# A change to a kernel

A Trainium2 kernel in raw Bass. Each change is traced through the code before it is run; then its result is given, and at the end why.

## The inputs

From the reference program:

~~~python
kernel_name = 'mk_xattn_seq_d4_seqx_r4_b0dc74'
~~~

The reference program's inputs, by name, type and shape:

~~~text
x: float32 [4, 512, 512]
ctx_2048: float32 [4, 1024, 512]
mask_BxS2_bf1: bool [4, 1024]
L0_xattn_ln1_w: float32 [512]
L0_xattn_ln1_b: float32 [512]
L0_xattn_ln2_w: float32 [512]
L0_xattn_ln2_b: float32 [512]
L0_xattn_maa_x: float32 [512]
L0_xattn_maa_w1: float32 [512, 160]
L0_xattn_maa_w2: float32 [5, 32, 512]
L0_xattn_maa_stack: float32 [5, 512]
L0_xattn_time_decay: float32 [512]
L0_xattn_decay_w1: float32 [512, 64]
L0_xattn_decay_w2: float32 [64, 512]
L0_xattn_faaaa: float32 [32, 16]
L0_xattn_Wr: float32 [512, 512]
L0_xattn_Wk: float32 [512, 512]
L0_xattn_Wv: float32 [512, 512]
L0_xattn_Wg: float32 [512, 512]
L0_xattn_Wo: float32 [512, 512]
L0_xattn_gn_w: float32 [512]
L0_xattn_gn_b: float32 [512]
L0_xattn_ffn_maa_k: float32 [512]
L0_xattn_ffn_maa_r: float32 [512]
L0_xattn_ffn_Wk: float32 [512, 512]
L0_xattn_ffn_Wr: float32 [512, 512]
L0_xattn_ffn_Wv: float32 [512, 512]
L1_xattn_ln1_w: float32 [512]
L1_xattn_ln1_b: float32 [512]
L1_xattn_ln2_w: float32 [512]
L1_xattn_ln2_b: float32 [512]
L1_xattn_maa_x: float32 [512]
L1_xattn_maa_w1: float32 [512, 160]
L1_xattn_maa_w2: float32 [5, 32, 512]
L1_xattn_maa_stack: float32 [1, 5, 512]
L1_xattn_time_decay: float32 [512]
L1_xattn_td_w1: float32 [512, 64]
L1_xattn_td_w2: float32 [64, 512]
L1_xattn_u: float32 [32, 16, 1]
L1_xattn_Wr: float32 [512, 512]
L1_xattn_Wk: float32 [512, 512]
L1_xattn_Wv: float32 [512, 512]
L1_xattn_Wg: float32 [512, 512]
L1_xattn_Wo: float32 [512, 512]
L1_xattn_gn_w: float32 [512]
L1_xattn_gn_b: float32 [512]
L1_xattn_ffn_maa_k: float32 [512]
L1_xattn_ffn_maa_r: float32 [512]
L1_xattn_Wfk: float32 [512, 512]
L1_xattn_Wfr: float32 [512, 512]
L1_xattn_Wfv: float32 [512, 512]
L2_xattn_ln1_w: float32 [512]
L2_xattn_ln1_b: float32 [512]
L2_xattn_ln2_w: float32 [512]
L2_xattn_ln2_b: float32 [512]
L2_xattn_maa_x: float32 [512]
L2_xattn_maa_w1: float32 [512, 160]
L2_xattn_maa_w2: float32 [5, 32, 512]
L2_xattn_maa_stack: float32 [1, 5, 512]
L2_xattn_time_decay: float32 [512]
L2_xattn_td_w1: float32 [512, 64]
L2_xattn_td_w2: float32 [64, 512]
L2_xattn_u: float32 [32, 16, 1]
L2_xattn_Wr: float32 [512, 512]
L2_xattn_Wk: float32 [512, 512]
L2_xattn_Wv: float32 [512, 512]
L2_xattn_Wg: float32 [512, 512]
L2_xattn_Wo: float32 [512, 512]
L2_xattn_gn_w: float32 [512]
L2_xattn_gn_b: float32 [512]
L2_xattn_ffn_maa_k: float32 [512]
L2_xattn_ffn_maa_r: float32 [512]
L2_xattn_Wfk: float32 [512, 512]
L2_xattn_Wfr: float32 [512, 512]
L2_xattn_Wfv: float32 [512, 512]
L3_xattn_Wq: float32 [512, 512]
L3_xattn_Wk: float32 [512, 512]
L3_xattn_Wv: float32 [512, 512]
L3_xattn_Wo: float32 [512, 512]
L3_xattn_ln_gamma: float32 [512]
L3_xattn_ln_beta: float32 [512]
L3_xattn_gate: float32 [1]
~~~

## The kernel

This version passes the check below. Parts that the changes do not touch are left out, as marked.

~~~python
from contextlib import ExitStack
import numpy as np
import concourse.bass as bass
from concourse import mybir
F32 = mybir.dt.float32
F32R = mybir.dt.float32r
U8 = mybir.dt.uint8
ALU = mybir.AluOpType
ACT = mybir.ActivationFunctionType
AX_X = mybir.AxisListType.X
P = 128
LAYERS = 3
B, T, E, H = 4, 512, 512, 32
S = E // H
KT = E // P
CHUNKS = 2
TC = T // CHUNKS
COLS = B * TC
HALF = COLS // 2
HB = B // 2
DM, DD = 32, 64
STREAMS = 5
EPS = 1e-5
JH = 8
STEPS = S + 1
AH = 16
AD = E // AH
SK = 1024
ST = SK // P
TT = T // P
HPT = P // AD
SCALE = AD ** -0.5
SQ = SK // 4
# ... lines 34 to 36 left out
SLOT = KT * E
WK, WV, WR, WG, WO, WFR, WFK, WFV = range(8)
NW = 8
NSLOT = 2
SLOT_LOADS = NW // NSLOT
ORDER = ["k", "v", "r", "w", "g"]
FAN = {"k": 0, "w": 1, "v": 2, "r": 3, "g": 4}
M_MIX, M_ACC, M_MEAN1, M_RSTD1, M_WFV, M_CHUNK = 0, 40, (48, 49, 50, 51), (55, 57), 68, 76
M_WO, M_MEAN2, M_RSTD2 = (52, 53, 54, 56, 58, 61, 62, 64), (59, 60, 65, 66), (63, 67)
J_W1, J_PROJ, J_GSUM, J_GVAR, J_VAR1, J_WFK, J_CHUNK = 0, 4, 48, 49, (50, 51), 62, 70
J_VAR2, J_WFR = (52, 54), (53, 55, 56, 57, 58, 59, 60, 61)
MIX_AHEAD = 12
G_STEPS = (0, 0, 0, 4, 8, 12, 16, 20)
G_OUT = (0, 1, 2, 4, 8, 12, 15, 19)
RING = 4
GQ = 4
J_AT = {"k": J_PROJ, "v": J_PROJ + 8, "r": J_PROJ + 16, "td": J_PROJ + 24, "w": J_PROJ + 28, "g": J_PROJ + 36}
CONSTS = 5
X_STORED = 16 * (1 + 2 * LAYERS * CHUNKS)
UNITS = KT * TT
Q_PART, K_PART = (0, 0, 1, 1), (0, 1, 0, 1)
A_VAR, A_T, A_PER = 0, 1, 1 + HPT * UNITS
A_HEAD = HPT * UNITS
def projected(step):
    j, part = step // TT, step % TT
    tiles = [("k", j + 1, part)] if part < 2 and j + 1 < KT else []
    return tiles + ([("q", j + 2)] if part == 1 and j + 2 < KT else [])
D_ORDER = [("mean", 0), ("mean", 1), ("q", 0), ("q", 1), ("rstd", 0), ("rstd", 1), ("k", 0, 0), ("k", 0, 1)] + [("v", st) for st in range(ST)]
for _step in range(UNITS + 2):
    D_ORDER += [("out", _step - 2)] if _step >= 2 else []
    D_ORDER += [("t", _step - 1, h) for h in range(HPT)] if 1 <= _step <= UNITS else []
    D_ORDER += projected(_step)
D_ORDER += [("wo", m) for m in range(KT)]
D_AT = {tile: n for n, tile in enumerate(D_ORDER)}
D_PER = len(D_ORDER)
class Count:
    def __init__(self, sem, per, credit=0):
        self.sem, self.per, self.credit, self.n = sem, per, credit, 0
    def inc(self, instruction, by=1):
        self.n += by
        instruction.then_inc(self.sem, by)
    def at(self, turn, n):
        return turn * self.per + (n + self.credit)
    def close(self):
        assert self.n == self.per, (self.sem, self.n, self.per)
def build(nc, a):
    ctx = ExitStack()
    with ctx:
        mem = ctx.enter_context(nc.sbuf_tensor("mem", [P, 4096 * 6], F32))
        psum = ctx.enter_context(nc.psum_tensor("psum", [P, 8, 512], F32))
        def sb(name, shape, dt=F32):
            return ctx.enter_context(nc.sbuf_tensor(name, shape, dt))
        def sem(name):
            return ctx.enter_context(nc.semaphore(name))
        def view(at, pattern=None, size=None, **dims):
            v = mem[:, at:at + size] if at < 4096 * 6 else mem2[:, at - 4096 * 6:at - 4096 * 6 + size]
            return v.rearrange(pattern, **dims) if pattern else v
# ... lines 94 to 109 left out
        with nc.sbuf_tensor("mem2", [P, 22840], F32) as mem2:
            pass
        side = ctx.enter_context(nc.sbuf_tensor("side", [P, 3 * 4096], F32))
        rest = ctx.enter_context(nc.sbuf_tensor("rest", [P, 22840 - 3 * 4096], F32))
        x = view(0, "p (k b t) -> p k b t", 4096, k=KT, b=B)
        hm = {s: view(4096 + 4096 * n, "p (i t) -> p i t", 4096, i=S) for n, s in enumerate("krwvg")}
        rr = view(4096 * 2, "p (m c) -> p m c", 4096, m=KT)
        x_new = view(4096 * 2, "p (k b t) -> p k b t", 4096, k=KT, b=B)
        kk = view(4096 * 1, "p (m c) -> p m c", 4096, m=KT)
        th_a = view(4096 * 5, None, COLS)
        th_b = view(4096 * 5 + COLS, None, COLS)
        tdh = view(4096 * 5 + 2 * COLS, None, COLS)
        xl = view(4096 * 3, "p (k b t) -> p k b t", 4096, k=KT, b=B)
        xl_sq = view(4096 * 1, "p (k b t) -> p k b t", 4096, k=KT, b=B)
        A = 4096 * 6
# ... lines 125 to 127 left out
        ROW = JH * (TC + 1)
        kv_flat = [view(A + ROW * n, None, ROW) for n in range(4)]
        s_flat = view(A + 8224, None, ROW)
        wt_flat = [view(A + at, None, ROW) for at in (10280, 16688)]
        kv = [t.rearrange("p (j t) -> p j t", j=JH) for t in kv_flat]
        s_ext = s_flat.rearrange("p (j t) -> p j t", j=JH)
        wt = [t.rearrange("p (j t) -> p j t", j=JH) for t in wt_flat]
        kr2 = view(A + 16688, "p (i t) -> p i t", JH * TC, i=JH)
        ruk = view(A + 16432, None, TC)
        ruk2 = view(4096 * 5 + 3 * COLS, "p (n t) -> p n t", 2 * TC, n=2)
        std = [ruk, view(A + 16688, None, TC)]
        att = hm["v"]
        gd = view(A, "p (j t) -> p j t", 4096, j=S)
        gsq = view(A + 4096, "p (j t) -> p j t", 4096, j=S)
        ogc = view(A + 4096, "p (k b t) -> p k b t", 4096, k=KT, b=B)
        gsum = view(A + 12336, None, TC)
        gstd = view(A + 12336 + TC, None, TC)
        R = A + 18744
        ring = [view(R + SLOT * n, None, SLOT) for n in range(NSLOT)]
        def par(at, n=0):
            return pars[:, at + n:at + n + 1]
        def par1(at, n=0):
            return pars1[:, at + n:at + n + 1]
        def bank_m(n):
            return psum[:, n % RING, :]
        def bank_j(n):
            return psum[:, RING + n % RING, :]
# ... lines 155 to 166 left out
        m_free = Count(sem("m_free"), M_CHUNK, RING)
        j_full = Count(sem("j_full"), J_CHUNK, J_CHUNK)
        j_free = Count(sem("j_free"), J_CHUNK, RING)
        layer_set = sem("layer_set")
# ... lines 171 to 177 left out
        lmix_ready = Count(sem("lmix_ready"), 2)
        mix_ready = Count(sem("mix_ready"), 2 * STREAMS)
        w_ready = Count(sem("w_ready"), 8)
        ruk_step = Count(sem("ruk_step"), 7)
# ... lines 182 to 193 left out
        first_m_full = Count(sem("first_m_full"), 6)
        first_m_free = Count(sem("first_m_free"), 6, RING)
        first_j_full = Count(sem("first_j_full"), 2)
        first_j_free = Count(sem("first_j_free"), 2, RING)
        first_sq = Count(sem("first_sq"), 2)
        first_rstd = Count(sem("first_rstd"), 2)
        first_xn = Count(sem("first_xn"), 2 * (KT - 1))
        first_xa = Count(sem("first_xa"), 2 * KT)
        first_sx = Count(sem("first_sx"), 2 * KT)
        j_end = {s: J_AT["td"] + 4 if s == "w" else J_AT[s] + 8 for s in ORDER}
        used_by = [(j_full, J_AT["k"] + 8), (j_full, J_AT["v"] + 8), (j_full, J_AT["r"] + 8), (j_full, J_AT["g"] + 8),
                   (m_full, M_WO[-1] + 1), (j_full, J_WFR[-1] + 1), (j_full, J_WFK + 8), (m_full, M_WFV + 8)]
        class Norm:
            def __init__(self, turn, m, j, halves, channels, tiles, halves0, channels0, src, diff, squares):
                self.turn, self.src, self.diff, self.squares = turn, src, diff, squares
                self.m_full, self.m_free = m
                self.j_full, self.j_free = j
                self.sq, self.rstd = halves
                self.xn, self.xa, self.sx = channels
                self.mean, self.spread, self.var = tiles
                self.halves0, self.channels0 = halves0, channels0
            def half_at(self, n):
                return self.halves0 + n + 1
            def channel_at(self, n, k):
                return self.channels0 + KT * n + k + 1
            def xn_at(self, n, k):
                return self.halves0 * (KT - 1) + (KT - 1) * n + k + 1
        def norm1(it):
            return Norm(it, (m_full, m_free), (j_full, j_free), (sq_ready, rstd_ready), (xn_ready, xa_ready, sx_ready), (M_MEAN1, M_RSTD1, J_VAR1),
                        0, 2 * KT, xl, xl, xl_sq)
        def norm2(it):
            return Norm(it, (m_full, m_free), (j_full, j_free), (sq_ready, rstd_ready), (xn_ready, xa_ready, sx_ready), (M_MEAN2, M_RSTD2, J_VAR2),
                        2, 0, x, mix[0], mix[1])
        def norm_first():
            return Norm(0, (first_m_full, first_m_free), (first_j_full, first_j_free), (first_sq, first_rstd), (first_xn, first_xa, first_sx),
                        ((0, 1, 2, 3), (4, 5), (0, 1)), 0, 0, xl, xl, xl_sq)
# ... lines 230 to 275 left out
        def bank_a(n):
            return psum[:, 4 + n % 2, :]
        def bank_d(n):
            return psum[:, 6 + n % 2, :]
        def banks_s(n):
            return psum[:, 2 * (n % 2):2 * (n % 2) + 2, :]
        part_order = [tile for tile in D_ORDER if tile[0] in "kq"]
        def part(tile, n):
            if tile[0] == "k":
                return k_part[n][:, tile[2] * 512:tile[2] * 512 + 512]
            return q_part[tile[1] % 2][n]
        def sides(b, e):
            return b * (16 * 2 * HPT * HPT * (KT // 2)) + 16 * 2 * HPT * HPT * (e // 2 + 1)
        def half(t, n):
            return t[:, :, HB * n:HB * n + HB, :]
        def half2(t, n):
            return half(t, n).rearrange("p k b t -> p k (b t)")
        def over(t, n):
            return t.rearrange("p (o c) -> p o c", o=1).broadcast_to((P, n, t.shape[1]))
        def kv_free(engine, it, step):
            if step >= 4:
                jh, n = (step - 4) // STEPS, (step - 4) % STEPS
                if n == S:
                    engine.wait_ge(m_full.sem, m_full.at(it, M_ACC + RING * jh + RING))
                else:
                    engine.wait_ge(acc_done.sem, acc_done.at(it, jh * S + n + 1))
        block = ctx.enter_context(nc.Block())
        @block.sync
        def _(sp):
# ... lines 305 to 307 left out
            def x_half(to, chunk, n):
                return to[chunk].rearrange("p (k b t) -> p k b t", k=KT, b=B)[:, :, HB * n:HB * n + HB, :]
# ... lines 310 to 316 left out
            def load_context(b):
                sp.dma_start(an.rearrange("p k s -> p (k s)"), a["ctx"][bass.ds(b, 1), :, :].rearrange("o p n -> (o p) n")).then_inc(cx_loaded, 16)
            def load_mask(b):
                sp.dma_start(mask_u, a["mask"][bass.ds(b, 1), :].broadcast_to((P, SK))).then_inc(mask_loaded, 16)
            def layer_traffic(layer, last):
                after = None if last else sp.snap(layer + 1)
                for chunk in range(CHUNKS):
                    it = layer * CHUNKS + chunk if last else sp.snap(layer * CHUNKS + chunk)
                    def load_weight(n):
                        tiles, end = used_by[n - NSLOT] if n >= NSLOT else used_by[n - NSLOT + NW]
                        sp.wait_ge(tiles.sem, tiles.at(it, end if n >= NSLOT else end - tiles.per))
                        src = a["big"][layer, n] if last else a["big"][bass.ds(layer, 1), n, :, :].rearrange("o p n -> (o p) n")
                        sp.dma_start(ring[n % NSLOT], src).then_inc(slot_loaded[n % NSLOT], 16)
                    if chunk == CHUNKS - 1:
                        sp.wait_ge(lmix_ready.sem, lmix_ready.at(it, 2))
                        if last:
                            sp.sem_inc(pars1_loaded, 16)
                        else:
                            sp.dma_start(pars1[:], a["pars1"][bass.ds(after, 1), :, :].rearrange("o p n -> (o p) n")).then_inc(pars1_loaded, 16)
                    for n in range(WO + 1):
                        load_weight(n)
                        if n == WG and chunk == CHUNKS - 1 and not last:
                            sp.wait_ge(j_full.sem, j_full.at(it, J_AT["w"] + 8))
                            sp.dma_start(small[:], a["small"][bass.ds(after, 1), :, :].rearrange("o p n -> (o p) n")).then_inc(small_loaded, 16)
                    load_weight(WFR)
                    sp.wait_ge(scan_set.sem, scan_set.at(it, 2 * S))
                    for n in range(2):
                        sp.dma_start(half(xl, n), x_half(a["xs"], 1 - chunk, n)).then_inc(xl_loaded[n], 16)
                    for n in range(GQ):
                        sp.wait_ge(og_ready.sem, og_ready.at(it, n + 1))
                        j = slice(S // GQ * n, S // GQ * (n + 1))
                        sp.dma_start(a["og"][:, j, :], att[:, j, :]).then_inc(og_stored, 16)
                    sp.wait_ge(og_stored, it * (16 * GQ) + 16 * GQ)
                    for b in range(B):
                        sp.dma_start(ogc[:, :, b, :], a["og"].rearrange("(b k h) j t -> b (h j) k t", b=B, k=KT)[b]).then_inc(og_loaded[b // HB], 16)
                    load_weight(WFK)
                    load_weight(WFV)
                    if chunk == CHUNKS - 1 and not last:
                        sp.wait_ge(fmix_ready.sem, fmix_ready.at(it, 4))
                        sp.dma_start(pars[:], a["pars"][bass.ds(after, 1), :, :].rearrange("o p n -> (o p) n")).then_inc(pars_loaded, 16)
                    if chunk == CHUNKS - 1 and last:
                        sp.wait_ge(xa_ready.sem, xa_ready.at(it, xa_ready.per))
                        sp.wait_ge(og_loaded[1], (it + 1) * (16 * HB))
                        for n in range(4):
                            sp.dma_start(at_w[n].rearrange("p k e -> p (k e)"), a["at_w"][n]).then_inc(at_loaded, 16)
                        sp.dma_start(lnp[:], a["at_ln"]).then_inc(at_loaded, 16)
# ... lines 363 to 373 left out
            def load_x(to, b, loaded):
                for c in range(CHUNKS):
                    sp.dma_start(to[:, :, c * TC:(c + 1) * TC],
                                 a["xs"][c].rearrange("p (k b t) -> p k b t", k=KT, b=B)[:, :, bass.ds(b, 1), :].rearrange("p k o t -> p k (o t)")).then_inc(loaded, 16)
# ... lines 378 to 380 left out
            def side_by_side(b, e):
                sp.wait_ge(d_free.sem, d_free.at(b, D_AT["k", e, 1] + 1))
                for g in range(HPT):
                    for h in range(HPT):
                        to, of = slice(AD * g, AD * g + AD), slice(AD * h, AD * h + AD)
                        sp.dma_start(k_side[e % 2][to, h, :], k_part[K_PART[g]][of, :]).then_inc(side_loaded[e % 2], 16)
                        sp.dma_start(q_side[e % 2][to, h, :], q_part[e % 2][Q_PART[g]][of, :]).then_inc(side_loaded[e % 2], 16)
# ... lines 388 to 407 left out
        def _(pe):
# ... lines 409 to 412 left out
            def norm_tile(norm, n):
                pe.wait_ge(norm.m_free.sem, norm.m_free.at(norm.turn, n + 1 - RING))
                return bank_m(n)
            def means(norm, n):
                for b in range(HB * n, HB * n + HB):
                    t = norm_tile(norm, norm.mean[b])
                    for k in range(KT):
                        last = mm(t[:, 0:TC], ones[:], norm.src[:, k, b, :], start=k == 0, stop=k == KT - 1)
                    norm.m_full.inc(last)
            def variances(norm, n):
                pe.wait_ge(norm.sq.sem, norm.sq.at(norm.turn, norm.half_at(n)))
                pe.wait_ge(norm.j_free.sem, norm.j_free.at(norm.turn, norm.var[n] + 1 - RING))
                t = bank_j(norm.var[n])
                for k in range(KT):
                    for q in range(P // H):
                        last = mm(t[H * q:H * q + H, 0:TC], ones[:, 0:H], norm.squares[:, k, HB * n + q % HB, :], start=k == 0, stop=k == KT - 1, skip_group_check=True)
                norm.j_full.inc(last)
            def spread(norm, n):
                pe.wait_ge(norm.rstd.sem, norm.rstd.at(norm.turn, norm.half_at(n)))
                t = norm_tile(norm, norm.spread[n])
                for o in range(HB):
                    last = mm(t[:, o * TC:(o + 1) * TC], pick[:, o, :], std[n], start=True, stop=True, skip_group_check=True)
                norm.m_full.inc(last)
# ... lines 436 to 443 left out
            with pe.Fori(0, LAYERS) as layer:
                with pe.Fori(0, CHUNKS) as chunk:
                    it = pe.snap(layer * CHUNKS + chunk)
                    def tile_m(n):
                        pe.wait_ge(m_free.sem, m_free.at(it, n + 1 - RING))
                        return bank_m(n)
                    def tile_j(n):
                        pe.wait_ge(j_free.sem, j_free.at(it, n + 1 - RING))
                        return bank_j(n)
                    def weight(n):
                        pe.wait_ge(slot_loaded[n % NSLOT], it * (16 * SLOT_LOADS) + 16 * (n // NSLOT + 1))
                        return ring[n % NSLOT]
                    pe.wait_ge(small_loaded, layer * 16 + 16)
                    def first_factor(n, part):
                        pe.wait_ge(lmix_ready.sem, lmix_ready.at(it, n + 1))
                        t = tile_j(J_W1 + 2 * n + part)
                        for k in range(KT):
                            last = mm(t, w1[:, k, DM * part:DM * part + P], half2(mix[1], n)[:, k, :], start=k == 0, stop=k == KT - 1)
                        j_full.inc(last)
                    def second_factor(q, n, k):
                        f = FAN[ORDER[q]]
                        if q == 0 and k == 0:
                            pe.wait_ge(j_free.sem, j_free.at(it, J_W1 + 2 * n + 2))
                        t = tile_m(M_MIX + 8 * q + 4 * n + k)
                        cols = slice(n * HALF, (n + 1) * HALF)
                        m_full.inc(mm(t, w2[:, f, P * k:P * k + P], (th_a if f < 4 else th_b)[:, cols], start=True, stop=True))
                    def second_factors(first, end):
                        for n in range(first, end):
                            second_factor(n // 8, n % 8 // KT, n % KT)
                    first_factor(0, 0)
                    first_factor(0, 1)
                    first_factor(1, 0)
                    second_factors(0, KT)
                    first_factor(1, 1)
                    second_factors(KT, MIX_AHEAD)
                    def project(q, s, pair):
                        t = tile_j(J_AT[s] + pair)
                        for o in range(2):
                            i, cols = 2 * pair + o, slice(o * TC, (o + 1) * TC)
                            if s == "w":
                                for b in range(B):
                                    last = mm(t[H * b:H * b + H, cols], td2[:, i, :], tdh[:, b * TC:(b + 1) * TC], start=True, stop=True)
                            else:
                                for k in range(KT):
                                    for b in range(B):
                                        last = mm(t[H * b:H * b + H, cols], w[:, k, i, :], mix[q % 2][:, k, b, :], start=k == 0, stop=k == KT - 1,
                                                  skip_group_check=True)
                        j_full.inc(last)
                    for q, s in enumerate(ORDER):
                        pe.wait_ge(mix_ready.sem, mix_ready.at(it, 2 * q + 2))
                        if s == "w":
                            for b in range(B):
                                t = tile_j(J_AT["td"] + b)
                                for k in range(KT):
                                    last = mm(t[:, 0:TC], td1[:, k, :], mix[q % 2][:, k, b, :], start=k == 0, stop=k == KT - 1)
                                j_full.inc(last)
                        else:
                            w = weight({"k": WK, "v": WV, "r": WR, "g": WG}[s]).rearrange("p (k i h) -> p k i h", k=KT, i=S)
                        for pair in range(S // 2 if s != "g" else 0):
                            if s == "w" and pair == 0:
                                pe.wait_ge(j_free.sem, j_free.at(it, J_AT["td"] + 4))
                            project(q, s, pair)
                            ahead = MIX_AHEAD + 8 * q + pair
                            second_factors(ahead, min(ahead + 1, 8 * STREAMS))
                    def position_sums(jh):
                        for j in range(JH * jh, JH * jh + JH):
                            if j % 2 == 0:
                                pe.wait_ge(m_free.sem, m_free.at(it, M_ACC + j // 2 + 1))
                            last = mm(bank_j(J_GSUM)[:, 0:TC], ident[:], att[:, j, :], start=j == 0, stop=j == S - 1, skip_group_check=True)
                        if jh == 1:
                            j_full.inc(last)
                    for jh in range(2):
                        tile_m(M_ACC + RING * jh + RING - 1)
                        for n in range(STEPS):
                            step = jh * STEPS + n
                            for pair in range(S // 2):
                                if G_STEPS[pair] == step:
                                    project(STREAMS - 1, "g", pair)
                            if step == 2 * STEPS - 4:
                                tile_j(J_GSUM)
                                position_sums(0)
                            pe.wait_ge(rs_ready.sem, rs_ready.at(it, step + 1))
                            for c in range(RING):
                                last = mm(bank_m(M_ACC + RING * jh + c), ident[:], kv[step % 4][:, 2 * c:2 * c + 2, 0:TC], start=n == 0, stop=n == STEPS - 1)
                                if n == STEPS - 1:
# ... lines 529 to 532 left out
                    pe.wait_ge(xl_loaded[0], it * 16 + 32)
                    means(norm, 0)
                    position_sums(1)
                    t = tile_j(J_GVAR)
                    for n in range(GQ):
                        pe.wait_ge(gn_act.sem, gn_act.at(it, n + 1))
                        for j in range(S // GQ * n, S // GQ * (n + 1)):
                            last = mm(t[:, 0:TC], ident[:], gsq[:, j, :], start=j == 0, stop=j == S - 1)
                    j_full.inc(last)
                    pe.wait_ge(xl_loaded[1], it * 16 + 32)
                    means(norm, 1)
                    wo_l = weight(WO).rearrange("p (k e) -> p k e", k=KT)
                    def output(n):
                        c, m = n // KT, n % KT
                        if m == 0:
                            pe.wait_ge(og_loaded[c], it * (16 * HB) + 16 * HB)
                        t = tile_m(M_WO[n])
                        for k in range(KT):
                            last = mm(t, wo_l[:, k, P * m:P * m + P], half2(ogc, c)[:, k, :], start=k == 0, stop=k == KT - 1)
                        m_full.inc(last)
# ... lines 553 to 598 left out
                def tile_d(n):
                    pe.wait_ge(d_free.sem, d_free.at(b, n + 1 - 2))
                    return bank_d(n)
                def tile_a(n):
                    pe.wait_ge(a_free.sem, a_free.at(b, n + 1 - 2))
                    return bank_a(n)
# ... lines 605 to 610 left out
                def project_tile(tile):
                    t = tile_d(D_AT[tile])
                    e = tile[1]
                    for k in range(KT):
                        if tile[0] == "k":
                            last = mm(t, wk[:, k, P * e:P * e + P], an[:, k, tile[2] * 512:tile[2] * 512 + 512], start=k == 0, stop=k == KT - 1)
                        else:
                            last = mm(t, wq[:, k, P * e:P * e + P], xq[:, k, :], start=k == 0, stop=k == KT - 1)
                    d_full.inc(last)
# ... lines 620 to 642 left out
                def scores(u, h):
                    e, q = u // TT, u % TT
                    if q == 0 and h == 0:
                        pe.wait_ge(side_loaded[e % 2], sides(b, e))
                    pe.wait_ge(s_free.sem, s_free.at(b, HPT * u + h + 1 - 2))
                    t = banks_s(HPT * u + h)
                    for sh in range(2):
                        last = mm(t[:, sh, :], q_side[e % 2][:, h, P * q:P * q + P].bitcast(F32R), k_side[e % 2][:, h, sh * 512:sh * 512 + 512].bitcast(F32R),
                                  start=True, stop=True)
                    s_full.inc(last)
                def transposed(u, h):
                    if h == 0:
                        pe.wait_ge(diag_ready.sem, diag_ready.at(b, u + 1))
                    for n, (t, full) in enumerate(((tile_a(A_T + HPT * u + h), a_full), (None, d_full))):
                        if n == 1:
                            t = tile_d(D_AT["t", u, h])
                        for o in range(4):
                            st = 4 * n + o
                            last = mm(t[:, P * o:P * o + P], probs[u % 2][:, h, P * st:P * st + P], diag[:, h, :], start=True, stop=True, skip_group_check=True)
                        full.inc(last)
                def weighted(u):
                    pe.wait_ge(a_free.sem, a_free.at(b, A_T + HPT * u + HPT))
                    t = tile_d(D_AT["out", u])
                    pe.wait_ge(d_free.sem, d_free.at(b, D_AT["t", u, HPT - 1] + 1))
                    e = u // TT
                    for st in range(ST):
                        for h in range(HPT):
                            last = mm(t[AD * h:AD * h + AD, 0:P], vals[:, st, (HPT * e + h) * AD:(HPT * e + h + 1) * AD], probs_t[:, st, h, :],
                                      start=st == 0, stop=st == ST - 1, skip_group_check=True)
                    d_full.inc(last)
# ... lines 673 to 691 left out
        def _(act):
# ... lines 693 to 699 left out
            def squares(norm, n):
                act.wait_ge(norm.m_free.sem, norm.m_free.at(norm.turn, norm.mean[HB * n + HB - 1] + 1))
                norm.sq.inc(f(half2(norm.squares, n), half2(norm.diff, n), ACT.Square))
            def deviations(norm, n):
                act.wait_ge(norm.j_full.sem, norm.j_full.at(norm.turn, norm.var[n] + 1))
                norm.j_free.inc(f(std[n], bank_j(norm.var[n])[:, 0:TC], ACT.Sqrt, bias=eps[:]))
            def edge(which, slot):
                return edges[:, which, bass.ds(slot, 1), :].rearrange("p s (k b o) -> p (s k) b o", k=KT, o=1)
            def affine(norm, n, scale, bias):
                for k in range(KT):
                    if k < KT - 1:
                        act.wait_ge(norm.xn.sem, norm.xn.at(norm.turn, norm.xn_at(n, k)))
                    else:
                        act.wait_ge(norm.m_free.sem, norm.m_free.at(norm.turn, norm.spread[n] + 1))
                    norm.xa.inc(f(xa[:, k, HB * n:HB * n + HB, 1:TC + 1], norm.diff[:, k, HB * n:HB * n + HB, :], ACT.Identity, scale=scale(k), bias=bias(k)))
            def keep_edge(norm, which):
                act.wait_ge(norm.xa.sem, norm.xa.at(norm.turn, norm.channel_at(1, KT - 1)))
                return f(edge(which, 1), xa[:, :, :, TC:TC + 1], ACT.Copy)
# ... lines 718 to 727 left out
            with act.Fori(0, LAYERS) as layer:
# ... lines 729 to 731 left out
                with act.Fori(0, CHUNKS) as chunk:
                    it = act.snap(layer * CHUNKS + chunk)
                    def full_j(n):
                        act.wait_ge(j_full.sem, j_full.at(it, n + 1))
                        return bank_j(n)
                    slot1 = act.snap(chunk * -1 + 1)
                    it_layer = act.snap(layer + chunk)
                    for n in range(2):
# ... lines 740 to 743 left out
                        j_free.inc(f(th_b[:, cols], t, ACT.Tanh))
                    def decay(pair):
                        act.wait_ge(j_free.sem, j_free.at(it, J_AT["w"] + pair + 1))
                        w_ready.inc(f(hm["w"][:, 2 * pair:2 * pair + 2, :], hm["w"][:, 2 * pair:2 * pair + 2, :], ACT.Exp, scale=-1.0))
                    for s in ORDER[:-1]:
# ... lines 749 to 754 left out
                        for pair in range(S // 2):
                            t = full_j(J_AT[s] + pair).rearrange("p (i t) -> p i t", i=2)
                            if s == "w":
                                for o in range(2):
                                    last = f(hm["w"][:, 2 * pair + o, :], t[:, o, :], ACT.Exp, bias=par(TDEC, 2 * pair + o))
                                j_free.inc(last)
                                if pair:
                                    decay(pair - 1)
                            else:
                                j_free.inc(f(hm[s][:, 2 * pair:2 * pair + 2, :], t, ACT.Copy))
                        if s == "w":
                            decay(S // 2 - 1)
                    def set_scan(n):
                        jh, i = n // S, n % S
                        if n == 0:
                            act.wait_ge(s_saved.sem, s_saved.at(it, 0))
                            act.wait_ge(w_ready.sem, w_ready.at(it, 8))
                            act.wait_ge(mix_ready.sem, mix_ready.at(it, 2 * STREAMS))
                            act.wait_ge(ruk_step.sem, ruk_step.at(it, 7))
                        kv_free(act, it, jh * STEPS + i)
                        f(kv[(jh * STEPS + i) % 4][:, :, 0:1], s_at[:, i, JH * jh:JH * jh + JH].rearrange("p (j o) -> p j o", o=1), ACT.Copy)
                        if n >= 2:
                            act.wait_ge(scan_ready.sem, scan_ready.at(it, n - 1))
                        scan_set.inc(f(wt[n % 2][:, :, 1:TC + 1], over(hm["w"][:, i, :], JH), ACT.Copy))
                    def collect(jh):
                        for c in range(RING):
                            act.wait_ge(m_full.sem, m_full.at(it, M_ACC + RING * jh + c + 1))
                            m_free.inc(f(att[:, JH * jh + 2 * c:JH * jh + 2 * c + 2, :].rearrange("p j t -> p (j t)"), bank_m(M_ACC + RING * jh + c), ACT.Copy))
                    set_scan(0)
                    set_scan(1)
                    for n in range(2 * S):
                        jh, i = n // S, n % S
                        act.wait_ge(scan_ready.sem, scan_ready.at(it, n + 1))
                        s_saved.inc(f(s_at[:, i, JH * jh:JH * jh + JH].rearrange("p (j o) -> p j o", o=1), s_ext[:, :, TC:TC + 1], ACT.Copy))
                        if n + 2 < 2 * S:
                            set_scan(n + 2)
                        if n in G_OUT:
                            pair = G_OUT.index(n)
                            t = full_j(J_AT["g"] + pair).rearrange("p (i t) -> p i t", i=2)
                            j_free.inc(f(hm["g"][:, 2 * pair:2 * pair + 2, :], t, ACT.Silu))
                        if n == S + 1:
                            collect(0)
                    collect(1)
                    t = full_j(J_GSUM)
                    j_free.inc(f(gsum, t[:, 0:TC], ACT.Copy, scale=-1.0 / S))
                    for n in range(GQ):
                        j = slice(S // GQ * n, S // GQ * (n + 1))
                        act.wait_ge(gn_step.sem, gn_step.at(it, n + 1))
                        gn_act.inc(f(gsq[:, j, :], gd[:, j, :], ACT.Square))
                    squares(norm1(it), 0)
                    t = full_j(J_GVAR)
                    j_free.inc(f(gstd, t[:, 0:TC], ACT.Sqrt, scale=1.0 / S, bias=eps[:]))
                    for n in range(GQ):
                        act.wait_ge(gn_step.sem, gn_step.at(it, GQ + 1 + n + 1))
                        for j in range(S // GQ * n, S // GQ * (n + 1)):
                            last = f(gd[:, j, :], gd[:, j, :], ACT.Identity, scale=par(GNW, j), bias=par(GNB, j))
                        gn_act.inc(last)
                    norm = norm1(it)
                    squares(norm, 1)
                    for n in range(2):
                        deviations(norm, n)
                    norm = norm2(it)
                    squares(norm, 0)
                    deviations(norm, 0)
                    act.wait_ge(edge_kept.sem, edge_kept.at(it, 0))
                    edge_set.inc(f(xa[:, :, :, 0:1], edge(0, chunk), ACT.Copy))
                    affine(norm, 0, lambda k: par(LN2W, k), lambda k: par(LN2B, k))
                    squares(norm, 1)
                    def feed(tiles, n, buf, fn):
                        c, m = n // KT, n % KT
                        t = full_j(tiles[n])
                        j_free.inc(f(buf[:, m, c * HALF:(c + 1) * HALF], t, fn))
                    for n in range(2 * KT):
                        if n == 1:
# ... lines 829 to 850 left out
                def full_a(n):
                    act.wait_ge(a_full.sem, a_full.at(b, n + 1))
                    return bank_a(n)
                def square(sh):
                    cols = slice(sh * 512, sh * 512 + 512)
                    act.wait_ge(d_free.sem, d_free.at(b, D_AT["mean", sh] + 1))
                    asq_ready.inc(f(asq[:, :, cols], an[:, :, cols], ACT.Square))
                def first_part(tile):
                    act.wait_ge(d_full.sem, d_full.at(b, D_AT[tile] + 1))
                    part_ready.inc(f(part(tile, 0).bitcast(F32R), bank_d(D_AT[tile]), ACT.Copy))
# ... lines 861 to 889 left out
        def _(dve):
# ... lines 891 to 898 left out
            def centre(norm, n):
                for b in range(HB * n, HB * n + HB):
                    dve.wait_ge(norm.m_full.sem, norm.m_full.at(norm.turn, norm.mean[b] + 1))
                    norm.m_free.inc(tt(norm.diff[:, :, b, :], norm.src[:, :, b, :], over(bank_m(norm.mean[b])[:, 0:TC], KT), ALU.subtract))
            def invert(norm, n):
                dve.wait_ge(norm.j_free.sem, norm.j_free.at(norm.turn, norm.var[n] + 1))
                norm.rstd.inc(nc.vector.reciprocal(std[n], std[n]))
            def scale(norm, n):
                dve.wait_ge(norm.m_full.sem, norm.m_full.at(norm.turn, norm.spread[n] + 1))
                for k in range(KT):
                    last = tt(half2(norm.diff, n)[:, k, :], half2(norm.diff, n)[:, k, :], bank_m(norm.spread[n]), ALU.mult)
                    (norm.xn if k < KT - 1 else norm.m_free).inc(last)
            def normalise(norm):
                for n in range(2):
                    centre(norm, n)
                for n in range(2):
                    invert(norm, n)
                for n in range(2):
                    scale(norm, n)
            def shift(norm, n):
                for k in range(KT):
                    dve.wait_ge(norm.xa.sem, norm.xa.at(norm.turn, norm.channel_at(n, k)))
                    h = xa[:, k, HB * n:HB * n + HB, :]
                    norm.sx.inc(tt(half(sx, n)[:, k], h[:, :, 0:TC], h[:, :, 1:TC + 1], ALU.subtract))
            def shifted_mix(norm, to, n, factor):
                for k in range(KT):
                    dve.wait_ge(norm.sx.sem, norm.sx.at(norm.turn, norm.channel_at(n, k)))
                    last = stt(half(to, n)[:, k], half(sx, n)[:, k], factor(k), half(xa, n)[:, k, :, 1:TC + 1], ALU.mult, ALU.add)
                return last
# ... lines 928 to 933 left out
            with dve.Fori(0, LAYERS) as layer:
                with dve.Fori(0, CHUNKS) as chunk:
                    it = dve.snap(layer * CHUNKS + chunk)
                    def full_m(n):
                        dve.wait_ge(m_full.sem, m_full.at(it, n + 1))
                        return bank_m(n)
                    dve.wait_ge(pars_loaded, layer * 16 + 16)
                    for q, s in enumerate(ORDER):
                        if q >= 2:
                            dve.wait_ge(j_full.sem, j_full.at(it, j_end[ORDER[q - 2]]))
                        if s == "g":
                            dve.wait_ge(j_free.sem, j_free.at(it, J_AT["r"] + 8))
                            for ih in range(2):
                                for i in range(JH):
# ... lines 948 to 954 left out
                        for n in range(2):
# ... lines 956 to 959 left out
                            mix_ready.inc(tt(half(mix[q % 2], n), half(mix[q % 2], n), half(xa, n)[:, :, :, 1:TC + 1], ALU.add))
                    dve.wait_ge(j_full.sem, j_full.at(it, J_AT["td"] + 4))
                    ruk_step.inc(nc.vector.memset(wt[0][:, :, 0:1], 0.0))
                    dve.wait_ge(ruk_step.sem, ruk_step.at(it, 7))
# ... lines 964 to 977 left out
                    dve.wait_ge(s_saved.sem, s_saved.at(it, 2 * S))
                    dve.wait_ge(j_free.sem, j_free.at(it, J_GSUM + 1))
                    for n in range(GQ):
                        j = slice(S // GQ * n, S // GQ * (n + 1))
                        gn_step.inc(tt(gd[:, j, :], att[:, j, :], over(gsum, S // GQ), ALU.add))
                    norm = norm1(it)
                    centre(norm, 0)
                    dve.wait_ge(j_free.sem, j_free.at(it, J_GVAR + 1))
                    gn_step.inc(nc.vector.reciprocal(gstd, gstd))
                    dve.wait_ge(gn_step.sem, gn_step.at(it, GQ + 1))
# ... lines 988 to 995 left out
                    def residual(n):
                        c, m = n // KT, n % KT
                        if m == 0:
                            dve.wait_ge(x_loaded[c], it * 16 + 16)
                        t = full_m(M_WO[n])
                        m_free.inc(tt(half2(x, c)[:, m, :], half2(x, c)[:, m, :], t, ALU.add))
                    def feed_mix(to, at, n):
                        fmix_ready.inc(shifted_mix(norm, to, n, lambda k: par(at, k)))
# ... lines 1004 to 1027 left out
                    feed_mix(mix[0], FMR, 1)
                    dve.wait_ge(j_full.sem, j_full.at(it, J_VAR2[1] + 1))
                    feed_mix(mix[1], FMK, 0)
                    feed_mix(mix[1], FMK, 1)
                    norm = norm1(it)
                    for n in range(2):
                        shift(norm, n)
                    dve.wait_ge(j_full.sem, j_full.at(it, J_WFK + 8))
                    for n in range(2):
                        lmix_ready.inc(shifted_mix(norm, mix[1], n, lambda k: par1(MAAX, k)))
# ... lines 1038 to 1051 left out
                def full_d(n):
                    dve.wait_ge(d_full.sem, d_full.at(b, n + 1))
                    return bank_d(n)
# ... lines 1055 to 1058 left out
                def second_part(tile):
                    n = part_order.index(tile)
                    dve.wait_ge(part_ready.sem, part_ready.at(b, n + 1))
                    d_free.inc(tt(part(tile, 1).bitcast(F32R), bank_d(D_AT[tile]), part(tile, 0).bitcast(F32R).bitcast(F32), ALU.subtract))
# ... lines 1063 to 1113 left out
        def _(pool):
# ... lines 1115 to 1117 left out
            with pool.Fori(0, LAYERS) as layer:
                with pool.Fori(0, CHUNKS) as chunk:
                    it = pool.snap(layer * CHUNKS + chunk)
                    pool.wait_ge(j_free.sem, j_free.at(it, J_AT["v"] + 8))
                    pool.wait_ge(mix_ready.sem, mix_ready.at(it, 2 * STREAMS))
                    for n in range(2 * S):
                        jh, i = n // S, n % S
# ... lines 1125 to 1127 left out
                    for c in range(2):
                        for m in range(KT):
                            pool.wait_ge(j_free.sem, j_free.at(it, J_WFK + KT * c + m + 1))
                            t = kk[:, m, c * HALF:(c + 1) * HALF]
                            kk_ready.inc(nc.gpsimd.tensor_tensor(t, t, t, ALU.mult))
                    for c in (kv_ready, kk_ready):
                        c.close()
def kernel(**inputs):
    import concourse.bacc as bacc
    from concourse.bass_utils import run_bass_kernel_spmd
    def arr(name):
        return np.asarray(inputs[name])
    def cols(v):
        return np.reshape(v, (KT, P)).T
    def per_head(v):
        return np.tile(np.reshape(v, (H, S)), (B, 1))
    def channel_major(wt):
        n = wt.shape[1]
        return wt.reshape(KT, P, n).transpose(1, 0, 2).reshape(P, KT * n)
    def by_position(wt):
        return wt.reshape(wt.shape[0], H, S).transpose(0, 2, 1).reshape(wt.shape[0], E)
# ... lines 1149 to 1151 left out
        def p(key):
            return arr(f"L{n}_xattn_{name.get(key, key)}")
# ... lines 1154 to 1170 left out
    arrays = {
# ... lines 1172 to 1182 left out
        "gate": np.tile(arr("L3_xattn_gate").reshape(1, 1), (P, 1)),
# ... lines 1184 to 1186 left out
    aps = {k: nc.dram_tensor(f"{k}_dram", v.shape, mybir.dt.from_np(v.dtype), kind="ExternalInput").ap() for k, v in arrays.items()}
    aps["og"] = nc.dram_tensor("og_dram", (B * H, S, TC), F32).ap()
    aps["xs"] = nc.dram_tensor("xs_dram", (CHUNKS, P, KT * COLS), F32).ap()
    aps["out"] = nc.dram_tensor("out_dram", (B, P, KT * T), F32, kind="ExternalOutput").ap()
# ... lines 1191 to 1195 left out
~~~

## The check

Each version is built for the chip and then run in the instruction-level simulator with its race detector on. The run must end, and the outputs must be finite and agree with the reference within bounds. A version can fail by a data race, a semaphore race, a deadlock, NaN or inf, wrong values, a read of memory that it has not written, or a refusal by the build. The simulator fills memory that was never written with NaN and refuses most reads of bytes that still belong to an earlier tile.

## Change 1, to the kernel above

~~~diff
--- before.py
+++ after.py
@@ -43,14 +43,15 @@
 FAN = {"k": 0, "w": 1, "v": 2, "r": 3, "g": 4}
 M_MIX, M_ACC, M_MEAN1, M_RSTD1, M_WFV, M_CHUNK = 0, 40, (48, 49, 50, 51), (55, 57), 68, 76
 M_WO, M_MEAN2, M_RSTD2 = (52, 53, 54, 56, 58, 61, 62, 64), (59, 60, 65, 66), (63, 67)
-J_W1, J_PROJ, J_GSUM, J_GVAR, J_VAR1, J_WFK, J_CHUNK = 0, 4, 48, 49, (50, 51), 62, 70
+J_W1, J_PROJ, J_GSUM, J_GVAR, J_VAR1, J_WFK, J_CHUNK = 0, 4, 46, 47, (50, 51), 62, 70
 J_VAR2, J_WFR = (52, 54), (53, 55, 56, 57, 58, 59, 60, 61)
 MIX_AHEAD = 12
-G_STEPS = (0, 0, 0, 4, 8, 12, 16, 20)
-G_OUT = (0, 1, 2, 4, 8, 12, 15, 19)
+G_STEPS = (0, 0, 0, 8, 16, 24)
+G_OUT = (0, 1, 2, 9, 16, 24)
 RING = 4
 GQ = 4
-J_AT = {"k": J_PROJ, "v": J_PROJ + 8, "r": J_PROJ + 16, "td": J_PROJ + 24, "w": J_PROJ + 28, "g": J_PROJ + 36}
+J_G = (40, 41, 42, 43, 44, 45, 48, 49)
+J_AT = {"k": J_PROJ, "v": J_PROJ + 8, "r": J_PROJ + 16, "td": J_PROJ + 24, "w": J_PROJ + 28}
 CONSTS = 5
 X_STORED = 16 * (1 + 2 * LAYERS * CHUNKS)
 UNITS = KT * TT
@@ -140,8 +141,8 @@
         gd = view(A, "p (j t) -> p j t", 4096, j=S)
         gsq = view(A + 4096, "p (j t) -> p j t", 4096, j=S)
         ogc = view(A + 4096, "p (k b t) -> p k b t", 4096, k=KT, b=B)
-        gsum = view(A + 12336, None, TC)
-        gstd = view(A + 12336 + TC, None, TC)
+        gsum = view(A + 8224, None, TC)
+        gstd = view(A + 8224 + TC, None, TC)
         R = A + 18744
         ring = [view(R + SLOT * n, None, SLOT) for n in range(NSLOT)]
         def par(at, n=0):
@@ -200,8 +201,8 @@
         first_xn = Count(sem("first_xn"), 2 * (KT - 1))
         first_xa = Count(sem("first_xa"), 2 * KT)
         first_sx = Count(sem("first_sx"), 2 * KT)
-        j_end = {s: J_AT["td"] + 4 if s == "w" else J_AT[s] + 8 for s in ORDER}
-        used_by = [(j_full, J_AT["k"] + 8), (j_full, J_AT["v"] + 8), (j_full, J_AT["r"] + 8), (j_full, J_AT["g"] + 8),
+        j_end = {s: J_AT[s] + 8 for s in ORDER[:STREAMS - 2]}
+        used_by = [(j_full, J_AT["k"] + 8), (j_full, J_AT["v"] + 8), (j_full, J_AT["r"] + 8), (j_full, J_G[-1] + 1),
                    (m_full, M_WO[-1] + 1), (j_full, J_WFR[-1] + 1), (j_full, J_WFK + 8), (m_full, M_WFV + 8)]
         class Norm:
             def __init__(self, turn, m, j, halves, channels, tiles, halves0, channels0, src, diff, squares):
@@ -338,7 +339,6 @@
                         if n == WG and chunk == CHUNKS - 1 and not last:
                             sp.wait_ge(j_full.sem, j_full.at(it, J_AT["w"] + 8))
                             sp.dma_start(small[:], a["small"][bass.ds(after, 1), :, :].rearrange("o p n -> (o p) n")).then_inc(small_loaded, 16)
-                    load_weight(WFR)
                     sp.wait_ge(scan_set.sem, scan_set.at(it, 2 * S))
                     for n in range(2):
                         sp.dma_start(half(xl, n), x_half(a["xs"], 1 - chunk, n)).then_inc(xl_loaded[n], 16)
@@ -349,8 +349,8 @@
                     sp.wait_ge(og_stored, it * (16 * GQ) + 16 * GQ)
                     for b in range(B):
                         sp.dma_start(ogc[:, :, b, :], a["og"].rearrange("(b k h) j t -> b (h j) k t", b=B, k=KT)[b]).then_inc(og_loaded[b // HB], 16)
-                    load_weight(WFK)
-                    load_weight(WFV)
+                    for n in (WFR, WFK, WFV):
+                        load_weight(n)
                     if chunk == CHUNKS - 1 and not last:
                         sp.wait_ge(fmix_ready.sem, fmix_ready.at(it, 4))
                         sp.dma_start(pars[:], a["pars"][bass.ds(after, 1), :, :].rearrange("o p n -> (o p) n")).then_inc(pars_loaded, 16)
@@ -477,7 +477,7 @@
                     first_factor(1, 1)
                     second_factors(KT, MIX_AHEAD)
                     def project(q, s, pair):
-                        t = tile_j(J_AT[s] + pair)
+                        t = tile_j(J_G[pair] if s == "g" else J_AT[s] + pair)
                         for o in range(2):
                             i, cols = 2 * pair + o, slice(o * TC, (o + 1) * TC)
                             if s == "w":
@@ -516,7 +516,7 @@
                         tile_m(M_ACC + RING * jh + RING - 1)
                         for n in range(STEPS):
                             step = jh * STEPS + n
-                            for pair in range(S // 2):
+                            for pair in range(len(G_STEPS)):
                                 if G_STEPS[pair] == step:
                                     project(STREAMS - 1, "g", pair)
                             if step == 2 * STEPS - 4:
@@ -539,6 +539,8 @@
                         for j in range(S // GQ * n, S // GQ * (n + 1)):
                             last = mm(t[:, 0:TC], ident[:], gsq[:, j, :], start=j == 0, stop=j == S - 1)
                     j_full.inc(last)
+                    for pair in range(len(G_STEPS), S // 2):
+                        project(STREAMS - 1, "g", pair)
                     pe.wait_ge(xl_loaded[1], it * 16 + 32)
                     means(norm, 1)
                     wo_l = weight(WO).rearrange("p (k e) -> p k e", k=KT)
@@ -780,6 +782,9 @@
                         for c in range(RING):
                             act.wait_ge(m_full.sem, m_full.at(it, M_ACC + RING * jh + c + 1))
                             m_free.inc(f(att[:, JH * jh + 2 * c:JH * jh + 2 * c + 2, :].rearrange("p j t -> p (j t)"), bank_m(M_ACC + RING * jh + c), ACT.Copy))
+                    def gate_out(pair):
+                        t = full_j(J_G[pair]).rearrange("p (i t) -> p i t", i=2)
+                        j_free.inc(f(hm["g"][:, 2 * pair:2 * pair + 2, :], t, ACT.Silu))
                     set_scan(0)
                     set_scan(1)
                     for n in range(2 * S):
@@ -789,10 +794,8 @@
                         if n + 2 < 2 * S:
                             set_scan(n + 2)
                         if n in G_OUT:
-                            pair = G_OUT.index(n)
-                            t = full_j(J_AT["g"] + pair).rearrange("p (i t) -> p i t", i=2)
-                            j_free.inc(f(hm["g"][:, 2 * pair:2 * pair + 2, :], t, ACT.Silu))
-                        if n == S + 1:
+                            gate_out(G_OUT.index(n))
+                        if n == S:
                             collect(0)
                     collect(1)
                     t = full_j(J_GSUM)
@@ -809,6 +812,8 @@
                         for j in range(S // GQ * n, S // GQ * (n + 1)):
                             last = f(gd[:, j, :], gd[:, j, :], ACT.Identity, scale=par(GNW, j), bias=par(GNB, j))
                         gn_act.inc(last)
+                        if n < 2:
+                            gate_out(len(G_STEPS) + n)
                     norm = norm1(it)
                     squares(norm, 1)
                     for n in range(2):
~~~

### Trace

1. Hunks in order.
- Constants: J_GSUM 48→46, J_GVAR 49→47. G_STEPS and G_OUT shrink to six entries. New `J_G = (40..45, 48, 49)`; "g" leaves J_AT.
- gsum and gstd move from A+12336 to A+8224.
- j_end keeps k, v, r; used_by[WG] ends at `J_G[-1] + 1` = 50.
- SP: WFR's load moves after the ogc loads.
- PE: `project` takes its tile from J_G; six pairs run in the scan, pairs 6 and 7 after GVAR.
- ACT: `gate_out`; `collect(0)` moves from n == S+1 to n == S; gates 6 and 7 sit in the Identity loop.

2. Does j_full follow tile numbers on PE? Scan pairs give 40..45, `position_sums(1)` gives 46, GVAR 47, the new loop 48 and 49, and norm1's variances 50 and 51. That is 8 g tiles plus two, as before, so J_CHUNK = 70 still closes. On ACT the frees run 40..45 (G_OUT), 46 after `collect(1)`, 47 at gstd, 48 after quarter 0, 49 after quarter 1, then `deviations` for 50 and 51. The two orders agree.

3. Banks, `bank_j(n)` = 4 + n % 4: tiles 40..45 take 4,5,6,7,4,5; 46 takes 6; 47 takes 7; 48 and 49 take 4 and 5; 50 and 51 take 6 and 7. `tile_j(n)` waits for the free of tile n-4. Tile 43 at step 8 needs 39; 44 at step 16 needs 40 (gate at n = 0); 45 at step 24 needs 41 (n = 1); 46 at step 30 needs 42 (n = 2); 47 needs 43 (n = 9); 48 needs 44 (n = 16); 49 needs 45 (n = 24); 50 needs 46. Every bank's previous reader has finished before PE writes it. GSUM's group is open in bank 6 from step 30 until `position_sums(1)`. Between the halves PE runs only bank_m work, since the last scan pair is at step 24, so no start flag clears bank 6's bits. The PSUM page says such a clear would ruin the sum silently; here none occurs.

4. Can the gates in the scan block? S = 16 and STEPS = 17, so scan n = 16 is step 17. Gate 3 at n = 9 needs PE at step 8. Gate 4 at n = 16 needs the project issued at step 16 before the wait `rs_ready.at(it, step + 1)`; PE reaches it after step 15, whose product comes from scan 15, already reported. Gate 5 at n = 24 needs the project at step 24, ahead of that step's wait; n = 24 is step 25. These are satisfied by earlier work.

5. Can `collect(0)` at n = 16 deadlock? It waits for m_full of M_ACC+0..3, incremented at step 16, which needs rs_ready 17. At that point ACT has issued s_saved 17 and scan_set 19. The DVE scan loop is among the left-out lines. The printed buffers bound it: `s_ext` is one buffer, so scan 16's product (step 17) must leave it before scan 17 overwrites it, and step 16's product comes before step 17's in the rs_ready count. Step 16 therefore does not need s_saved 18. Its kv slot, 16 % 4 = 0, needs acc_done 13, past already: `set_scan(18)` waited at step 19 for acc_done 16. The next `set_scan(19)` would wait for the same m_full anyway.

6. Does the earlier collect overwrite v still in use? `att = hm["v"]`; collect(0) writes rows 0..7. Those serve jh = 0, whose products all enter the accumulation that m_full closes. jh = 1 uses rows 8..15. `collect(1)` keeps its place. PE's `tile_m(47)` waits for exactly those frees.

7. Is A+8224 free when gsum is written? gsum occupies 8224..8479 and gstd 8480..8735, both inside s_flat (8224..10279). The last ACT read of `s_ext` is on the same queue before `collect(1)`. DVE's last scan and product feed rs_ready, then PE, then the m_full that collect(1) waits for. `full_j(J_GSUM)` follows. That chain orders every earlier DVE access, and DVE's wait `s_saved.at(it, 2 * S)`, ahead of the gn_step that ACT waits for, orders ACT's last read before gstd. If mix[1] also covers this range (its view is left out), its next writer is norm2's `squares`, which waits for norm2's `centre` on DVE, issued after the gsum and gstd uses in DVE's order.

8. Why must gsum move? Pairs 6 and 7 read `mix[q % 2]` with q = 4, so mix[0]. Its view is unprinted, but since g is projected during the scan it must lie clear of kv, s and wt; A+12336..16431 fits the gaps, where gsum used to be. With the move no printed write lands there before the late projects. The next write to mix[0] is norm2's `centre` (`diff = mix[0]`), which waits for M_MEAN2 tiles that PE issues after pairs 6 and 7; the TensorE page states that matmuls complete in program order.

9. Late operand `w`: the closure holds `weight(WG)` = ring[1]. WFR (5) reloads ring[1] only after `j_full.at(it, 50)`, that is after tile 49. WO goes to ring[0]. Could SP now stall? og_ready needs gn_act and the gates, which need tiles 48 and 49; neither needs WFR. After the og loads j_full 50 is reached, and slot 1 still receives its loads in the order WV, WG, WFR, WFV. layer_traffic's printed part keeps per-slot order.

10. ACT in the Identity loop: after quarter 0 it waits for j_full 49, and PE's tile 48 waits only for tile 44's free. After quarter 1 it waits for j_full 50, and tile 49 waits for tile 45. PE reaches `xl_loaded[1]` afterwards. If DVE centres half 1 before its second gn_step group (left out), it waits for PE's means, which wait for no late gate. No cycle forms.

11. Is hm["g"] complete when DVE multiplies? Pairs 6 and 7 hold rows 12..15, quarter 3. The og lines are partly left out, but og must wait for gn_act's second group. Quarter 3's increment follows both gates on ACT, whose queue the pages give as strict FIFO, with eight instructions on from gate 7 at least. The bytes of rows 12..15 are ruk2, last used in the scan or before it, so the delay only loosens that.

12. Other counts: DVE's `j_free.at(it, J_GSUM + 1)` = 47 is reached only with tiles 0..46 freed; `J_GVAR + 1` = 48 is reached after gstd, before gates 6 and 7. `invert` at 51 needs tile 50, after both gates. `j_end[ORDER[q - 2]]` indexes k, v, r only for q = 2, 3, 4, so no key is missing in the printed uses.

13. Weighing: no fault was found. The riskiest access is the late read of mix[0] and ring[1] by pairs 6 and 7; it is closed by the moved gsum line and by `(j_full, J_G[-1] + 1)` in used_by. The residual risk lies in the unprinted DVE scan and og lines. The forecast is that the version will pass.

Verdict before the run: it passes the check (chance of passing: 87 in 100).

### Result

The version passed the check.

## Why change 1 passed

A near version failed with a data race:

~~~text
RaceCondition: Single-core race (core 0)
WRITE(mem2) without proper synchronization with prior op READ(mem2) which is PE instruction #1326, but this WRITE is only synchronized with PE instructions through #1324.
Prior Instruction I-2547 :  PE Matmult out=[dt.float32@psum_set+133120:[[4096, 32], [1, 256]]] in=[dt.float32@mem2_set+12592:[[22840, 128], [1, 256]], dt.float32@mem2_set+21176:[[22840, 128], [1, 32]]] start_tensor_calc=True stop_tensor_calc=False tile_size=(128, 32) tile_position=(0, 32) 
[cut]
~~~

From that version to this one:

~~~diff
--- before.py
+++ after.py
@@ -142,6 +142,6 @@
         gsq = view(A + 4096, "p (j t) -> p j t", 4096, j=S)
         ogc = view(A + 4096, "p (k b t) -> p k b t", 4096, k=KT, b=B)
-        gsum = view(A + 12336, None, TC)
-        gstd = view(A + 12336 + TC, None, TC)
+        gsum = view(A + 8224, None, TC)
+        gstd = view(A + 8224 + TC, None, TC)
         R = A + 18744
         ring = [view(R + SLOT * n, None, SLOT) for n in range(NSLOT)]
~~~

The riskiest edit is the late pair of g projections, `for pair in range(len(G_STEPS), S // 2)`, placed after the GVAR group. They read `mix[0]` after ACT has written `gsum` and with nothing that orders them against ACT's write of `gstd`.

The near version, with both still at A+12336, shows the clash. Its message names a PE read of mem2+12592, which is 12336 + 256, the old `gstd`. The other operand, 21176, lies 384 into `ring[1]` (18744 + 2048 = 20792), so i = 12, k = 0: pair 6. The output, 133120 = 32·4096 + 2048, is partition 32 of bank 4: tile 48, b = 1. So `mix[0]` starts at A+12336, although its view is not printed. The write side is cut; likely it is the `gstd` Sqrt, which waits only for `full_j(J_GVAR)`, and PE issues the late matmul after that.

At A+8224 both tiles lie in `s_flat`, dead by then: `collect(1)` waits for the sums fed by the last products, and ACT's last `s_ext` copy is covered before `gstd` by DVE's wait `s_saved.at(it, 2 * S)`, ahead of the gn_step that ACT waits for.

The rule comes from the code and the message: a wait on tile 47 does not cover later matmuls. `gsum` at the old place would also have overwritten k = 0, b = 0 before pair 6 read it (inferred from the code; the message shows only the race).

On a chip. No chip run of this version is shown, and a pass in the simulator leaves that open.

The trace in hindsight. The forecast was right. Step 8 decided it: it asked why `gsum` must move, placed `mix[0]` at A+12336..16431 from the gaps, and saw that the late pairs still read it; the near version's operand address confirms that. Step 7 closed the new place. One statement in step 11 is false: the bytes of rows 12..15 are not all `ruk2`. `ruk2` is 2 * TC = 512 columns from 4096 * 5 + 3 * COLS, so it covers only rows 12 and 13, the rows of pair 6; the verdict does not turn on it.

Step 5 leaned on the left-out DVE scan lines, step 6 on v's row use by `jh`, and step 11 on unprinted og lines and on "last used in the scan" for `ruk2`. For the simulator the pass shows the outcome: no deadlock at the earlier `collect(0)` and no race on rows 12..15 were found.

To carry over. When a matmul is moved later, check every scratch tile that shares bytes with its operands, and whether the wait before each write there covers the moved matmul or only an earlier one.
